# A change to a kernel

A Trainium2 kernel in Tile. Each change is traced through the code before it is run; then its result is given, and at the end why.

## The inputs

From the reference program:

~~~python
kernel_name = 'mk_gnn_resnorm_d1_gnn_r8_99b27d'
_drawn_inputs = setup_inputs
def setup_inputs(seed: int=0):
    np.random.seed(seed)
    _w = jnp.asarray
    def _rec_inputs():
        import jax
        import jax.numpy as jnp
        _gk = jax.random.key(seed)
        x = -0.0003713 + 1 * jax.random.normal(jax.random.fold_in(_gk, 1), (6250, 128), jnp.float32)
        _s = jax.random.randint(jax.random.fold_in(_gk, 2), (100000,), 0, 6250, jnp.int32)
        _d = jax.random.randint(jax.random.fold_in(_gk, 3), (100000,), 0, 6250, jnp.int32)
        _loop = jnp.arange(6250, dtype=jnp.int32)
        src = jnp.concatenate([_s, _d, _loop])
        dst = jnp.concatenate([_d, _s, _loop])
        _o = jnp.argsort(dst, stable=True)
        src = src[_o]
        dst = dst[_o]
        edge_attr_128 = 5.93493e-05 + 1.00006 * jax.random.normal(jax.random.fold_in(_gk, 11), (206250, 128), jnp.float32)
        return (x, src, dst, edge_attr_128)
    x, src, dst, edge_attr_128 = _rec_inputs()
    def _L0_gnn_setup():
        import jax, jax.numpy as jnp
        import numpy as np
        N_NODES = 12500
        N_EDGES = 75000
        HIDDEN = 128
        key = jax.random.key(seed)
        ks = jax.random.split(key, 12)
        s = 0.05
        x = jax.random.normal(ks[0], (N_NODES, HIDDEN), dtype=jnp.float32)
        edge_index = jax.random.randint(ks[1], (2, N_EDGES), 0, N_NODES, dtype=jnp.int64)
        edge_features = jax.random.normal(ks[2], (N_EDGES, HIDDEN), dtype=jnp.float32)
        global_feat = jax.random.normal(ks[3], (1, HIDDEN), dtype=jnp.float32)
        W_c = jax.random.normal(ks[4], (3 * HIDDEN, HIDDEN), dtype=jnp.float32) * s
        b_c = jnp.zeros((HIDDEN,), dtype=jnp.float32)
        W1 = jax.random.normal(ks[5], (HIDDEN, HIDDEN), dtype=jnp.float32) * s
        b1 = jnp.zeros((HIDDEN,), dtype=jnp.float32)
        W2 = jax.random.normal(ks[6], (HIDDEN, HIDDEN), dtype=jnp.float32) * s
        b2 = jnp.zeros((HIDDEN,), dtype=jnp.float32)
        W3 = jax.random.normal(ks[7], (HIDDEN, HIDDEN), dtype=jnp.float32) * s
        b3 = jnp.zeros((HIDDEN,), dtype=jnp.float32)
        return {'x': x, 'edge_index': edge_index, 'edge_features': edge_features, 'global_feat': global_feat, 'W_c': W_c, 'b_c': b_c, 'W1': W1, 'b1': b1, 'W2': W2, 'b2': b2, 'W3': W3, 'b3': b3}
    _L0_gnn_all = _L0_gnn_setup()
    _L0_gnn_in = {k: v for k, v in _L0_gnn_all.items() if k in ('global_feat', 'W_c', 'b_c', 'W1', 'b1', 'W2', 'b2', 'W3', 'b3')}
    del _L0_gnn_all
    return {'x': x, 'src': src, 'dst': dst, 'edge_attr_128': edge_attr_128, 'L0_gnn_global_feat': _L0_gnn_in['global_feat'], 'L0_gnn_W_c': _L0_gnn_in['W_c'], 'L0_gnn_b_c': _L0_gnn_in['b_c'], 'L0_gnn_W1': _L0_gnn_in['W1'], 'L0_gnn_b1': _L0_gnn_in['b1'], 'L0_gnn_W2': _L0_gnn_in['W2'], 'L0_gnn_b2': _L0_gnn_in['b2'], 'L0_gnn_W3': _L0_gnn_in['W3'], 'L0_gnn_b3': _L0_gnn_in['b3']}
def setup_inputs(seed=0):
    import zlib
    import numpy as np
    out = dict(_drawn_inputs(seed))
    spreads = {'L0_gnn_b_c': (0.0, 0.8),
     'L0_gnn_b1': (0.0, 0.8),
     'L0_gnn_b2': (0.0, 0.303),
     'L0_gnn_b3': (0.0, 0.1)}
    factors = {}
    for name, (base, spread) in spreads.items():
        noise = np.random.default_rng([zlib.crc32(name.encode()), seed]).standard_normal(out[name].shape)
        drawn = base * np.exp(spread * noise) if base else spread * noise
        out[name] = jnp.asarray(drawn.astype(out[name].dtype))
    for name, factor in factors.items():
        out[name] = (out[name] * factor).astype(out[name].dtype)
    return out
~~~

## The kernel

This version passes the check below. Lines that stand in the diff are not repeated here, as marked.

~~~python
from contextlib import ExitStack
import concourse.bass as bass
import concourse.tile as tile
from concourse import mybir
from concourse._compat import with_exitstack
F32 = mybir.dt.float32
BF16 = mybir.dt.bfloat16
I32 = mybir.dt.int32
U8 = mybir.dt.uint8
AF = mybir.ActivationFunctionType
ALU = mybir.AluOpType
DVE = mybir.EngineType.DVE
# ... lines 13 to 23 stand in the diff
    tc: tile.TileContext,
    x: bass.AP,
    src: bass.AP,
    edge_attr: bass.AP,
    global_feat: bass.AP,
    w_c: bass.AP,
    b_c: bass.AP,
    w1: bass.AP,
    b1: bass.AP,
    w2: bass.AP,
    b2: bass.AP,
    w3: bass.AP,
    b3: bass.AP,
    out: bass.AP,
):
    nc = tc.nc
    N, D = x.shape
    E = edge_attr.shape[0]
    assert D == P and E >= P
# ... lines 43 to 261 stand in the diff
        away = work.tile([P, 4 * P], F32, name="away")
        nc.scalar.activation(away[:, :w], z_ps[:, :w], AF.Abs, bias=bias)
        nc.scalar.activation(away[:, :w], away[:, :w], AF.Exp, scale=-1.0)
        nc.scalar.activation(away[:, :w], away[:, :w], AF.Ln, bias=ones[:, :1])
        h = work.tile([P, 4 * P], F32, name=name)
        nc.vector.tensor_scalar(h[:, :w], z_ps[:, :w], bias, 0.0, op0=ALU.add, op1=ALU.max)
        nc.vector.tensor_add(h[:, :w], h[:, :w], away[:, :w])
        return h
    def project(wt, rhs, w):
        z_ps = ps.tile([P, 4 * P], F32, name="z_ps", bufs=3)
        nc.tensor.matmul(z_ps[:, :w], wt, rhs, start=True, stop=True)
# ... lines 273 to 278 stand in the diff
                         start=False, stop=True)
        comb = work.tile([P, 4 * P], F32, name="comb")
        nc.scalar.activation(comb[:, :w], comb_ps[:, :w], AF.Identity, bias=c_bias)
        h1 = softplus(project(w_sb["w1"], comb[:, :w], w), cols[:, 1:2], w, "h1")
        h2 = softplus(project(w_sb["w2"], h1[:, :w], w), cols[:, 2:3], w, "h2")
        y = work.tile([P, 4, D], F32, name="y")
        stats = work.tile([P, 4, nc.vector.BN_STATS_DIM], F32, name="stats")
        mv = work.tile([P, 4, nc.vector.BN_AGGR_DIM], F32, name="mv")
        rstd = work.tile([P, 3, 4], F32, name="rstd")
        for q0 in range(0, w, P):
            q, r = q0 // P, min(P, w - q0)
# ... lines 290 to 296 stand in the diff
            if lo == hi:
                continue
            v, g, t = (rstd[:r, i, lo:hi] for i in range(3))
            nc.vector.tensor_scalar(v, mv[:r, lo:hi, 1], EPS, None, op0=ALU.add)
            nc.scalar.activation(g, v, AF.Ln)
            nc.scalar.activation(g, g, AF.Exp, scale=-0.5)
            nc.vector.tensor_mul(t, g, g)
            nc.vector.tensor_mul(t, t, v)
            nc.vector.tensor_scalar(t, t, -0.5, 1.5, op0=ALU.mult, op1=ALU.add)
            nc.vector.tensor_mul(g, g, t)
            for q in range(lo, hi):
                nc.vector.tensor_scalar(y[:r, q, :], y[:r, q, :], mv[:r, q, 0:1],
                                        rstd[:r, 1, q:q + 1], op0=ALU.subtract, op1=ALU.mult)
            m0 = n0 + lo * P
            nc.sync.dma_start(
                out[m0:m0 + (hi - lo) * r, :].rearrange("(b p) d -> p b d", p=r), y[:r, lo:hi, :])
_PRE = "L0_gnn_"
_INS = ["x", "src", "edge_attr_128"] + [
    _PRE + n for n in ("global_feat", "W_c", "b_c", "W1", "b1", "W2", "b2", "W3", "b3")]
def kernel(**inputs):
    import numpy as np
    import concourse.bacc as bacc
    from concourse.bass_utils import run_bass_kernel_spmd
    nc = bacc.Bacc("TRN2", target_bir_lowering=False, num_devices=1)
    arrays, args = {}, []
    for name in _INS:
        a = np.ascontiguousarray(inputs[name])
        arrays[f"in_{name}"] = a
        args.append(nc.dram_tensor(f"in_{name}", a.shape, mybir.dt.from_np(a.dtype),
                                   kind="ExternalInput").ap())
    args.append(nc.dram_tensor("out_0", inputs["x"].shape, F32, kind="ExternalOutput").ap())
    with tile.TileContext(nc) as tc:
        kernel_body(tc, *args)
    r = run_bass_kernel_spmd(nc, [arrays], core_ids=[0])
    return r.results[0]["out_0"]
~~~

## The check

Each version is built for the chip and then run in the instruction-level simulator with its race detector on. The run must end, and the outputs must be finite and agree with the reference within bounds. A version can fail by a data race, a semaphore race, a deadlock, NaN or inf, wrong values, a read of memory that it has not written, or a refusal by the build. The simulator fills memory that was never written with NaN and refuses most reads of bytes that still belong to an earlier tile. Tile gives a tile its slot at its first write; tiles of one tag take their slots in the order in which the code first writes them, while other ready work may be reordered; a deadlock over slots is found when the kernel is built.

## Change 1, to the kernel above

~~~diff
--- before.py
+++ after.py
@@ -13,11 +13,12 @@
 PSUM = bass.MemoryType.PSUM
 P = 128
 LOAD_COLS = 9
-GROUP_COLS = 90
-SUB = 2
-SC = SUB * P
-SC_PER_LOAD = 8
 EPS = 1e-5
+GROUPS = ((64, 1), (192, 2), (384, 2), (384, 2), (288, 2), (144, 2), (92, 1), (64, 1))
+CHUNK_ROWS = 1024
+FILL = 12
+POS_COLS = 8
+ROW_COLS = 64
 @with_exitstack
 def kernel_body(
     ctx: ExitStack,
@@ -43,219 +44,393 @@
     NB = N // P + 1
     T, R = divmod(E, P)
     TC = T + (R > 0)
-    NSC = (E + NB * (SC - 1)) // SC
-    ROWS = NSC * SC
     W = D + 1
+    groups = []
+    c0 = 0
+    for size, sub in GROUPS:
+        c1 = min(TC, c0 + size)
+        if c1 > c0:
+            nsc = ((c1 - c0) * P + NB * (sub * P - 1)) // (sub * P)
+            groups.append((c0, c1, sub, nsc))
+        c0 = c1
+    assert c0 == TC
+    G = len(groups)
+    assert all(nsc * sub * P <= 1 << 16 for _, _, sub, nsc in groups)
+    NSC_MAX = max(g[3] for g in groups)
+    C_MAX = max(g[1] - g[0] for g in groups)
     const = ctx.enter_context(tc.tile_pool(name="const", bufs=1))
-    iota_f = const.tile([P, P], F32, name="iota_f")
-    nc.gpsimd.iota(iota_f, pattern=[[1, P]], base=0, channel_multiplier=0,
+    dram = ctx.enter_context(tc.tile_pool(name="dram", bufs=1, space=bass.MemoryType.DRAM))
+    iota_f = const.tile([P, (G + 1) * P + 1], F32, name="iota_f")
+    nc.gpsimd.iota(iota_f, pattern=[[1, (G + 1) * P + 1]], base=0, channel_multiplier=0,
                    allow_small_or_imprecise_dtypes=True)
     part_f = const.tile([P, 1], F32, name="part_f")
     nc.gpsimd.iota(part_f, pattern=[[0, 1]], base=0, channel_multiplier=1,
                    allow_small_or_imprecise_dtypes=True)
-    ident = const.tile([P, P], F32, name="ident")
-    nc.vector.tensor_scalar(ident, iota_f, part_f, None, op0=ALU.is_equal)
-    after = const.tile([P, P], F32, name="after")
-    nc.vector.tensor_scalar(after, iota_f, part_f, None, op0=ALU.is_gt)
     ones = const.tile([P, P], F32, name="ones")
     nc.vector.memset(ones, 1.0)
-    offs = const.tile([1, NSC], I32, name="offs")
+    ones_h = const.tile([P, P], BF16, name="ones_h")
+    nc.vector.memset(ones_h, 1.0)
+    iota_h = const.tile([P, P], BF16, name="iota_h")
+    nc.vector.tensor_copy(iota_h, iota_f[:, :P])
+    after_h = const.tile([P, P], BF16, name="after_h")
+    nc.vector.tensor_scalar(after_h, iota_f[:, :P], part_f, None, op0=ALU.is_gt)
+    scale_h = const.tile([2, P], BF16, name="scale_h")
+    nc.vector.memset(scale_h, 1.0)
+    nc.vector.memset(scale_h[:1, :], 256.0)
+    ident = const.tile([P, P], F32, name="ident")
+    nc.vector.tensor_scalar(ident, iota_f[:, :P], part_f, None, op0=ALU.is_equal)
     sums_t = const.tile([P, NB * P], F32, name="sums_t")
-    nc.gpsimd.memset(sums_t, 0.0)
+    c_bias = const.tile([P, 1], F32, name="c_bias")
     wc_sb = const.tile([P, 3, D], F32, name="wc_sb")
-    nc.scalar.dma_start(wc_sb, w_c.rearrange("(k p) d -> p k d", p=P))
-    w_sb = {}
-    for name, w in (("w1", w1), ("w2", w2), ("w3", w3)):
-        w_sb[name] = const.tile([P, D], F32, name=f"{name}_sb")
-        nc.scalar.dma_start(w_sb[name], w)
+    w_sb = {n: const.tile([P, D], F32, name=f"{n}_sb") for n in ("w1", "w2", "w3")}
     cols = const.tile([P, 4], F32, name="cols")
-    for i, v in enumerate((b_c, b1, b2, global_feat.rearrange("o d -> (o d)"))):
-        nc.scalar.dma_start(cols[:, i:i + 1], v.rearrange("(p o) -> p o", o=1))
     b3_row = const.tile([1, D], F32, name="b3_row")
-    nc.scalar.dma_start(b3_row, b3.rearrange("(o d) -> o d", o=1))
-    c_bias = const.tile([P, 1], F32, name="c_bias")
-    dram = ctx.enter_context(tc.tile_pool(name="dram", bufs=1, space=bass.MemoryType.DRAM))
-    bucketed = dram.tile([ROWS + NB * SUB * P, W], F32, name="bucketed")
+    x_t = const.tile([P, N], F32, name="x_t")
+    rows_of = [nsc * sub * P for _, _, sub, nsc in groups]
+    place_rows = [rows_of[0]] + [max(rows_of[1 + i::2], default=0) for i in range(2)]
+    places = [dram.tile([r, W], F32, name=f"place{i}") for i, r in enumerate(place_rows) if r]
+    place_of = [0 if g == 0 else 1 + (g - 1) % 2 for g in range(G)]
+    def node_rows_of(pool, engine, n0, n):
+        t = pool.tile([P, 4, D], F32, name="x_sb")
+        if n // P:
+            engine.dma_start(t[:, :n // P, :],
+                             x[n0:n0 + n // P * P, :].rearrange("(b p) d -> p b d", p=P))
+        if n % P:
+            engine.dma_start(t[:n % P, n // P, :], x[n0 + n // P * P:n0 + n, :])
+        return t
     with ExitStack() as phase:
         keep = phase.enter_context(tc.tile_pool(name="keep", bufs=1))
-        scans = phase.enter_context(tc.tile_pool(name="scans", bufs=2))
-        rows_p = phase.enter_context(tc.tile_pool(name="rows", bufs=4))
+        per = phase.enter_context(tc.tile_pool(name="per", bufs=2))
+        hots_p = phase.enter_context(tc.tile_pool(name="in_block", bufs=3))
+        rows_p = phase.enter_context(tc.tile_pool(name="rows", bufs=5))
+        chunks_p = phase.enter_context(tc.tile_pool(name="chunks", bufs=4))
+        hots = phase.enter_context(tc.tile_pool(name="hots", bufs=2))
         ps = phase.enter_context(tc.tile_pool(name="ps", bufs=1, space=PSUM))
         src_i = keep.tile([P, TC], I32, name="src_i")
-        if R:
-            nc.vector.memset(src_i[:, T:TC], 0)
-        nc.sync.dma_start(src_i[:, :T], src[:P * T].rearrange("(p t) -> p t", p=P))
-        if R:
-            nc.sync.dma_start(src_i[:R, T:TC], src[P * T:].rearrange("(p o) -> p o", o=1))
-        ZR = 7
-        zeros = keep.tile([P, ZR * W], F32, name="zeros")
-        nc.gpsimd.memset(zeros, 0.0)
-        tail = (NSC - NB) * SC
-        for r0 in range(tail, ROWS, P * ZR):
-            k = min(ZR, (ROWS - r0) // P)
-            nc.sync.dma_start(
-                bucketed[r0:r0 + P * k, :].rearrange("(p k) c -> p (k c)", p=P),
-                zeros[:, :k * W],
-            )
-        node = keep.tile([P, TC], F32, name="node", tag="t0")
-        wrap = keep.tile([P, TC], F32, name="wrap", tag="t1")
-        nc.vector.tensor_copy(node, src_i)
-        nc.vector.tensor_scalar(wrap, node, 0.0, float(N), op0=ALU.is_lt, op1=ALU.mult)
-        nc.vector.tensor_add(node, node, wrap)
-        nc.vector.tensor_scalar(node, node, -1.0, float(N), op0=ALU.max, op1=ALU.min)
-        nc.vector.tensor_scalar(wrap, node, 0.0, float(N + 1), op0=ALU.is_lt, op1=ALU.mult)
-        nc.vector.tensor_add(src_i, node, wrap)
-        part_i = keep.tile([P, TC], I32, name="part_i", tag="t1")
         block = keep.tile([P, TC], BF16, name="block")
-        nc.vector.tensor_scalar(part_i, src_i, 7, None, op0=ALU.arith_shift_right)
-        nc.vector.tensor_copy(block, part_i)
-        if R:
-            none = keep.tile([P, 1], F32, name="none")
-            nc.vector.tensor_scalar(none, part_f, R - 0.5, 128.0, op0=ALU.is_gt, op1=ALU.mult)
-            nc.vector.tensor_add(block[:, T:TC], block[:, T:TC], none)
-        low_i = keep.tile([P, TC], I32, name="low_i", tag="t0")
         low = keep.tile([P, TC], F32, name="low")
-        nc.vector.tensor_scalar(low_i, src_i, P - 1, None, op0=ALU.bitwise_and)
-        nc.vector.tensor_copy(low, low_i)
-        in_block = keep.tile([P, NB, TC], U8, name="in_block")
-        count = keep.tile([P, NB], F32, name="count")
-        for b in range(NB):
-            nc.vector.tensor_scalar(in_block[:, b, :], block, float(b), None, op0=ALU.is_equal,
-                                    op1=ALU.add, accum_out=count[:, b:b + 1])
-        before_ps = ps.tile([P, NB], F32, name="before_ps")
-        nc.tensor.matmul(before_ps, after, count, start=True, stop=True)
-        total_ps = ps.tile([P, NB], F32, name="total_ps")
-        nc.tensor.matmul(total_ps, ones, count, start=True, stop=True)
-        total = keep.tile([P, NB], F32, name="total")
-        nc.vector.tensor_copy(total, total_ps)
-        size_i = keep.tile([P, NB], I32, name="size_i")
-        nc.vector.tensor_scalar(size_i, total, float(SC - 1), None, op0=ALU.add)
-        nc.vector.tensor_scalar(size_i, size_i, SC.bit_length() - 1, None,
-                                op0=ALU.arith_shift_right)
-        size = keep.tile([P, NB], F32, name="size")
-        nc.vector.tensor_copy(size, size_i)
-        end = keep.tile([P, NB], F32, name="end")
-        nc.vector.tensor_tensor_scan(end, ones[:, :NB], size, 0.0, op0=ALU.mult, op1=ALU.add)
-        start = keep.tile([P, NB], F32, name="start")
-        nc.vector.tensor_sub(start, end, size)
-        nc.vector.tensor_scalar(start, start, float(SC), None, op0=ALU.mult)
-        base = keep.tile([P, NB], F32, name="base")
-        nc.vector.scalar_tensor_tensor(base, start, -1.0, before_ps, op0=ALU.add, op1=ALU.add)
-        pad_f = keep.tile([P, NB, SUB], F32, name="pad_f")
-        pad_end = keep.tile([P, NB], F32, name="pad_end")
-        over = keep.tile([P, NB, SUB], F32, name="over")
-        spare = keep.tile([P, NB, SUB], F32, name="spare")
-        pad_i = keep.tile([P, NB, SUB], I32, name="pad_i")
-        nc.gpsimd.iota(spare, pattern=[[SUB * P, NB], [P, SUB]], base=ROWS, channel_multiplier=1,
-                       allow_small_or_imprecise_dtypes=True)
-        nc.vector.tensor_add(pad_end, start, total)
-        for k in range(SUB):
-            nc.vector.tensor_scalar(pad_f[:, :, k], pad_end, part_f, float(k * P),
-                                    op0=ALU.add, op1=ALU.add)
-            nc.vector.scalar_tensor_tensor(over[:, :, k], end, float(SC), pad_f[:, :, k],
-                                           op0=ALU.mult, op1=ALU.is_le)
-        nc.vector.tensor_sub(spare, spare, pad_f)
-        nc.vector.tensor_mul(spare, spare, over)
-        nc.vector.tensor_add(pad_i, pad_f, spare)
-        end_ps = ps.tile([NB, P], F32, name="end_ps")
-        nc.tensor.transpose(end_ps, end, ident)
-        end_t = keep.tile([NB, 1], F32, name="end_t")
-        nc.vector.tensor_copy(end_t, end_ps[:, :1])
-        chunk_f = keep.tile([NB, NSC], F32, name="chunk_f")
-        nc.gpsimd.iota(chunk_f, pattern=[[1, NSC]], base=0, channel_multiplier=0,
-                       allow_small_or_imprecise_dtypes=True)
-        nc.vector.tensor_scalar(chunk_f, chunk_f, end_t, None, op0=ALU.is_ge)
-        for c0 in range(0, NSC, 512):
-            c1 = min(NSC, c0 + 512)
-            ended = ps.tile([1, 512], F32, name="ended", bufs=2)
-            nc.tensor.matmul(ended[:, :c1 - c0], ones[:NB, :1], chunk_f[:, c0:c1],
-                             start=True, stop=True)
-            nc.vector.tensor_scalar(offs[:, c0:c1], ended[:, :c1 - c0], float(NB - 1), float(P),
-                                    op0=ALU.min, op1=ALU.mult)
-        def scatter(rows, index):
-            s = nc.gpsimd.indirect_dma_start(
-                out=bucketed[:, :], out_offset=bass.IndirectOffsetOnAxis(ap=index, axis=0),
-                in_=rows, in_offset=None)
-            tc.declare_no_dep(s.ins, group="scatter", reason="no two edges have one position")
-            tc.add_to_no_dep_group("scatter", s.ins)
-        for b in range(NB):
-            for k in range(SUB):
-                scatter(zeros[:, :W], pad_i[:, b, k:k + 1])
-        pos_f = keep.tile([P, TC], F32, name="pos_f", tag="t0")
-        nc.vector.memset(pos_f, 0.0)
-        pos = keep.tile([P, TC], I32, name="pos", tag="t1")
-        last = None
-        g0 = 0
-        while g0 < TC:
-            g1 = min(TC, g0 + GROUP_COLS)
-            if TC - g1 <= 1:
-                g1 = TC
-            n = g1 - g0
-            scan = scans.tile([P, NB, GROUP_COLS + 1], F32, name="scan")
-            for b in range(NB):
-                first = base[:, b:b + 1] if last is None else last[0][:, b, last[1] - 1:last[1]]
-                nc.vector.tensor_tensor_scan(scan[:, b, :n], ones[:, :n], in_block[:, b, g0:g1],
-                                             first, op0=ALU.mult, op1=ALU.add)
-                nc.vector.copy_predicated(pos_f[:, g0:g1], in_block[:, b, g0:g1], scan[:, b, :n])
-            last = (scan, n)
-            nc.vector.tensor_copy(pos[:, g0:g1], pos_f[:, g0:g1])
-            for c0 in range(g0, min(g1, T), LOAD_COLS):
-                k = min(LOAD_COLS, min(g1, T) - c0)
-                rows = rows_p.tile([P, LOAD_COLS, W], F32, name="rows")
+        chunk_i = keep.tile([NB, NSC_MAX], F32, name="chunk_i")
+        fill = keep.tile([P, FILL * W], F32, name="fill")
+        def node_codes(c0, c1):
+            n = c1 - c0
+            part = src_i[:, c0:c1]
+            node = per.tile([P, C_MAX], F32, name="node", bufs=1)[:, :n]
+            wrap = per.tile([P, C_MAX], F32, name="wrap", bufs=1)[:, :n]
+            nc.vector.tensor_copy(node, part)
+            nc.vector.tensor_scalar(wrap, node, 0.0, float(N), op0=ALU.is_lt, op1=ALU.mult)
+            nc.vector.tensor_add(node, node, wrap)
+            nc.vector.tensor_scalar(node, node, -1.0, float(N), op0=ALU.max, op1=ALU.min)
+            nc.vector.tensor_scalar(wrap, node, 0.0, float(N + 1), op0=ALU.is_lt, op1=ALU.mult)
+            nc.vector.tensor_add(part, node, wrap)
+            part_i = wrap.bitcast(I32)
+            nc.vector.tensor_scalar(part_i, part, 7, None, op0=ALU.arith_shift_right)
+            nc.vector.tensor_copy(block[:, c0:c1], part_i)
+            if R and c1 == TC:
+                none = keep.tile([P, 1], F32, name="none")
+                nc.vector.tensor_scalar(none, part_f, R - 0.5, 128.0, op0=ALU.is_gt, op1=ALU.mult)
+                nc.vector.tensor_add(block[:, T:TC], block[:, T:TC], none)
+            low_i = node.bitcast(I32)
+            nc.vector.tensor_scalar(low_i, part, P - 1, None, op0=ALU.bitwise_and)
+            nc.vector.tensor_copy(low[:, c0:c1], low_i)
+            for g, (a, b, _, _) in enumerate(groups):
+                a, b = max(a, c0), min(b, c1)
+                if a < b:
+                    nc.vector.tensor_scalar(low[:, a:b], low[:, a:b], float(1 + P * g), None,
+                                            op0=ALU.add)
+        def fill_rows(place, r0, r1):
+            for r in range(r0, r1, P * FILL):
+                k = min(FILL, (r1 - r) // P)
                 nc.sync.dma_start(
+                    places[place][r:r + P * k, :].rearrange("(p k) c -> p (k c)", p=P),
+                    fill[:, :k * W])
+        offs_of, pos_of = {}, {}
+        def positions(g):
+            c0, c1, sub, nsc = groups[g]
+            sc = sub * P
+            steps = []
+            parts = [(a, min(c1, a + P)) for a in range(c0, c1, P)]
+            in_block, n_sb, gb_row = {}, {}, {}
+            n_all = per.tile([P, 4, NB], BF16, name="n_all")
+            pos = per.tile([P, C_MAX], I32, name="pos")
+            pos_of[g] = pos
+            got = {}
+            def count(k):
+                a, b = parts[k]
+                n = b - a
+                ib = hots_p.tile([P, P, NB], BF16, name="ib")
+                in_block[k] = ib
+                nc.vector.tensor_tensor(
+                    ib[:, :n, :], block[:, a:b].unsqueeze(2).to_broadcast([P, n, NB]),
+                    iota_h[:, :NB].unsqueeze(1).to_broadcast([P, n, NB]), op=ALU.is_equal)
+            def count2(k):
+                n = parts[k][1] - parts[k][0]
+                n_ps = ps.tile([P, NB], F32, name="n_ps")
+                for b in range(NB):
+                    nc.tensor.matmul(n_ps[:n, b:b + 1], in_block[k][:, :n, b], ones_h[:, :1],
+                                     start=True, stop=True)
+                nc.scalar.copy(n_all[:n, k, :], n_ps[:n, :])
+            def totals():
+                small = ps.tile([P, 4, P], F32, name="small")
+                for k, (a, b) in enumerate(parts):
+                    nc.tensor.matmul(small[:, 0, :NB], ones_h[:b - a, :], n_all[:b - a, k, :],
+                                     start=(k == 0), stop=(k == len(parts) - 1))
+                size_i = per.tile([P, NB], I32, name="size_i")
+                size = per.tile([P, NB], F32, name="size")
+                end = per.tile([P, NB], F32, name="end")
+                start = per.tile([P, NB], F32, name="start")
+                nc.vector.tensor_scalar(size_i, small[:, 0, :NB], float(sc - 1), None, op0=ALU.add)
+                nc.vector.tensor_scalar(size_i, size_i, sc.bit_length() - 1, None,
+                                        op0=ALU.arith_shift_right)
+                nc.vector.tensor_copy(size, size_i)
+                nc.vector.tensor_tensor_scan(end, ones[:, :NB], size, 0.0,
+                                             op0=ALU.mult, op1=ALU.add)
+                nc.vector.tensor_sub(start, end, size)
+                nc.vector.tensor_scalar(start, start, float(sc), None, op0=ALU.mult)
+                got["start"], got["end"] = start, end
+            def before(k):
+                a, b = parts[k]
+                n = b - a
+                small = ps.tile([P, 4, P], F32, name="small")
+                for q in range(k):
+                    m = parts[q][1] - parts[q][0]
+                    nc.tensor.matmul(small[:n, 0, :NB], ones_h[:m, :n], n_all[:m, q, :],
+                                     start=(q == 0), stop=False)
+                nc.tensor.matmul(small[:n, 0, :NB], after_h[:n, :n], n_all[:n, k, :],
+                                 start=(k == 0), stop=True)
+                gb = per.tile([P, NB], I32, name="gb")
+                nc.vector.tensor_add(gb[:n, :], small[:n, 0, :NB], got["start"][:n, :])
+                half = per.tile([P, 2, NB], I32, name="half")
+                nc.vector.tensor_scalar(half[:n, 0], gb[:n, :], 8, None,
+                                        op0=ALU.arith_shift_right)
+                nc.vector.tensor_scalar(half[:n, 1], gb[:n, :], 255, None, op0=ALU.bitwise_and)
+                half_h = per.tile([P, 2, NB], BF16, name="half_h")
+                nc.vector.tensor_copy(half_h[:n], half[:n])
+                for r0 in range(0, n, ROW_COLS):
+                    r1 = min(n, r0 + ROW_COLS)
+                    row = per.tile([2, ROW_COLS * NB], BF16, name="gb_row")
+                    gb_row[k, r0] = row
+                    for h in range(2):
+                        nc.sync.dma_start(row[h:h + 1, :(r1 - r0) * NB], half_h[r0:r1, h, :])
+            def place(k, j0, j1):
+                a, b = parts[k]
+                m = j1 - j0
+                pr = ps.tile([P, 512], F32, name="pr", bufs=2)
+                ib = in_block[k][:, j0:j1, :].rearrange("p g b -> p (g b)")
+                nc.tensor.matmul(pr[:, :m * NB], after_h, ib, start=True, stop=False)
+                r0 = j0 // ROW_COLS * ROW_COLS
+                nc.tensor.matmul(pr[:, :m * NB], scale_h,
+                                 gb_row[k, r0][:, (j0 - r0) * NB:(j1 - r0) * NB],
+                                 start=False, stop=True)
+                got[k, j0] = pr
+            def place2(k, j0, j1):
+                a, b = parts[k]
+                m = j1 - j0
+                pr = got.pop((k, j0))
+                ib = in_block[k][:, j0:j1, :].rearrange("p g b -> p (g b)")
+                at = per.tile([P, POS_COLS * NB], F32, name="at")
+                nc.vector.tensor_mul(at[:, :m * NB], pr[:, :m * NB], ib)
+                with nc.allow_low_precision("whole numbers below 2^24"):
+                    nc.vector.tensor_reduce(
+                        pos[:, a - c0 + j0:a - c0 + j1],
+                        at[:, :m * NB].rearrange("p (g b) -> p g b", b=NB),
+                        axis=mybir.AxisListType.X, op=ALU.add)
+            def chunk_map():
+                small = ps.tile([P, 4, P], F32, name="small")
+                end_t = per.tile([NB, 1], F32, name="end_t")
+                nc.tensor.transpose(small[:NB, 0, :], got["end"], ident)
+                nc.vector.tensor_copy(end_t, small[:NB, 0, :1])
+                ended = per.tile([NB, NSC_MAX], F32, name="ended")
+                nc.vector.tensor_scalar(ended[:, :nsc], chunk_i[:, :nsc], end_t, None,
+                                        op0=ALU.is_ge)
+                offs = per.tile([1, NSC_MAX], I32, name="offs")
+                offs_of[g] = offs
+                flat = ps.tile([P, 4, P], F32, name="small").rearrange("p a b -> p (a b)")
+                nc.tensor.matmul(flat[:1, :nsc], ones[:NB, :1], ended[:, :nsc],
+                                 start=True, stop=True)
+                nc.vector.tensor_scalar(offs[:, :nsc], flat[:1, :nsc], float(NB - 1), float(P),
+                                        op0=ALU.min, op1=ALU.mult)
+            for k in range(len(parts)):
+                steps.append(lambda k=k: count(k))
+                if k:
+                    steps.append(lambda k=k: count2(k - 1))
+            steps.append(lambda: count2(len(parts) - 1))
+            steps.append(totals)
+            todo = []
+            for k, (a, b) in enumerate(parts):
+                steps.append(lambda k=k: before(k)) if k == 0 else None
+                for j0 in range(0, b - a, POS_COLS):
+                    j1 = min(b - a, j0 + POS_COLS)
+                    steps.append(lambda k=k, j0=j0, j1=j1: place(k, j0, j1))
+                    if todo:
+                        steps.append(todo.pop())
+                    todo.append(lambda k=k, j0=j0, j1=j1: place2(k, j0, j1))
+                    if j0 == 0 and k + 1 < len(parts):
+                        steps.append(lambda k=k: before(k + 1))
+            steps.append(todo.pop())
+            steps.append(chunk_map)
+            return steps
+        def reduce_steps(g):
+            c0, c1, sub, nsc = groups[g]
+            per_load = CHUNK_ROWS // (sub * P)
+            src_rows = places[place_of[g]]
+            code = iota_f[:, 1 + P * g:1 + P * (g + 1)]
+            loads = [(s, min(per_load, nsc - s)) for s in range(0, nsc, per_load)]
+            chunks, hot_of = {}, {}
+            def load(i):
+                s, k = loads[i]
+                t = chunks_p.tile([P, CHUNK_ROWS // P, W], F32, name="chunks")
+                chunks[i] = t
+                nc.sync.dma_start(
+                    t[:, :k * sub].rearrange("p (s j) c -> p s (j c)", j=sub),
+                    src_rows[s * sub * P:(s + k) * sub * P, :].rearrange(
+                        "(s p j) c -> p s (j c)", p=P, j=sub))
+            def match(i):
+                s, k = loads[i]
+                m = k * sub
+                hot = hots.tile([P, CHUNK_ROWS // P, P], F32, name="hot")
+                hot_of[i] = hot
+                nc.vector.tensor_tensor(
+                    hot[:, :m], chunks[i][:, :m, D:W].to_broadcast([P, m, P]),
+                    code.unsqueeze(1).to_broadcast([P, m, P]), op=ALU.is_equal)
+            def total(i):
+                s0, k = loads[i]
+                _, at = nc.values_load_multi_w_load_instructions(
+                    offs_of[g][:, s0:s0 + k], engines=[DVE], min_val=0, max_val=(NB - 1) * P,
+                    skip_runtime_bounds_check_because="it is held under the last block")
+                t, hot = chunks.pop(i), hot_of.pop(i)
+                for s in range(k):
+                    part = ps.tile([P, P], F32, name="part", bufs=3)
+                    for j in range(sub):
+                        nc.tensor.matmul(part, t[:, s * sub + j, :D], hot[:, s * sub + j],
+                                         start=(j == 0), stop=(j == sub - 1))
+                    here = sums_t[:, bass.ds(at[s], P)]
+                    nc.vector.tensor_add(here, here, part)
+            steps = []
+            n = len(loads)
+            for i in range(min(2, n)):
+                steps.append(lambda i=i: load(i))
+            for i in range(n + 1):
+                def one(i=i):
+                    if i + 2 < n:
+                        load(i + 2)
+                    if i < n:
+                        match(i)
+                    if i:
+                        total(i - 1)
+                steps.append(one)
+            return steps
+        def node_rows():
+            steps = []
+            def bias():
+                small = ps.tile([P, 4, P], F32, name="turned")
+                nc.tensor.matmul(small[:, 0, :1], wc_sb[:, 2, :], cols[:, 3:4],
+                                 start=True, stop=True)
+                nc.vector.tensor_add(c_bias, small[:, 0, :1], cols[:, 0:1])
+            def turn(b0):
+                n0, n1 = b0 * P, min(N, (b0 + 4) * P)
+                x_sb = node_rows_of(per, nc.sync, n0, n1 - n0)
+                turned = ps.tile([P, 4, P], F32, name="turned")
+                for b in range(b0, -(-n1 // P)):
+                    r = min(P, N - b * P)
+                    nc.tensor.transpose(turned[:, b - b0, :r], x_sb[:r, b - b0, :], ident[:r, :r])
+                nc.scalar.copy(x_t[:, n0:n1], turned.rearrange("p b n -> p (b n)")[:, :n1 - n0])
+            steps.append(bias)
+            for b0 in range(0, -(-N // P), 4):
+                steps.append(lambda b0=b0: turn(b0))
+            return steps
+        pieces = []
+        for g, (a, b, _, _) in enumerate(groups):
+            for c in range(a, min(b, T), LOAD_COLS):
+                pieces.append((g, c, min(LOAD_COLS, min(b, T) - c), P))
+            if R and b == TC:
+                pieces.append((g, T, 1, R))
+        rows_at = {}
+        def load_rows(i):
+            if i >= len(pieces):
+                return
+            g, c, k, r = pieces[i]
+            rows = rows_p.tile([P, LOAD_COLS, W], F32, name="rows")
+            rows_at[i] = rows
+            if r == P:
+                nc.scalar.dma_start(
                     rows[:, :k, :D],
-                    edge_attr[:P * T, :].rearrange("(p t) d -> p t d", p=P)[:, c0:c0 + k, :])
-                nc.scalar.copy(rows[:, :k, D:W], low[:, c0:c0 + k].unsqueeze(2))
-                for j in range(k):
-                    scatter(rows[:, j, :], pos[:, c0 + j:c0 + j + 1])
-            g0 = g1
-        if R:
-            rows = rows_p.tile([P, LOAD_COLS, W], F32, name="rows")
-            nc.sync.dma_start(rows[:R, 0, :D], edge_attr[P * T:, :])
-            nc.scalar.copy(rows[:R, 0, D:W], low[:R, T:TC])
-            scatter(rows[:R, 0, :], pos[:R, T:TC])
-    xs = ctx.enter_context(tc.tile_pool(name="xs", bufs=1))
-    x_sb = xs.tile([P, NB, D], F32, name="x_sb")
-    nc.scalar.dma_start(x_sb[:, :N // P, :], x[:N // P * P, :].rearrange("(b p) d -> p b d", p=P))
-    if N % P:
-        nc.scalar.dma_start(x_sb[:N % P, N // P, :], x[N // P * P:, :])
-    x_t = xs.tile([P, N], F32, name="x_t")
-    with ExitStack() as phase:
-        chunks_p = phase.enter_context(tc.tile_pool(name="chunks", bufs=4))
-        hots = phase.enter_context(tc.tile_pool(name="hots", bufs=6))
-        ps = phase.enter_context(tc.tile_pool(name="ps", bufs=4, space=PSUM))
-        ps_x = phase.enter_context(tc.tile_pool(name="ps_x", bufs=2, space=PSUM))
-        bias_ps = ps_x.tile([P, 4, P], F32, name="turned")
-        nc.tensor.matmul(bias_ps[:, 0, :1], wc_sb[:, 2, :], cols[:, 3:4], start=True, stop=True)
-        nc.vector.tensor_add(c_bias, bias_ps[:, 0, :1], cols[:, 0:1])
-        for b0 in range(0, NB, 4):
-            n0, n1 = b0 * P, min(N, (b0 + 4) * P)
-            if n0 >= n1:
-                break
-            turned = ps_x.tile([P, 4, P], F32, name="turned")
-            for b in range(b0, -(-n1 // P)):
-                r = min(P, N - b * P)
-                nc.tensor.transpose(turned[:, b - b0, :r], x_sb[:r, b, :], ident[:r, :r])
-            nc.scalar.copy(x_t[:, n0:n1], turned.rearrange("p b n -> p (b n)")[:, :n1 - n0])
-        for s0 in range(0, NSC, SC_PER_LOAD):
-            k = min(SC_PER_LOAD, NSC - s0)
-            chunks = chunks_p.tile([P, SC_PER_LOAD, SUB, W], F32, name="chunks")
-            nc.sync.dma_start(
-                chunks[:, :k].rearrange("p s j c -> p s (j c)"),
-                bucketed[s0 * SC:(s0 + k) * SC, :].rearrange("(s p j) c -> p s (j c)", p=P, j=SUB))
-            _, at = nc.values_load_multi_w_load_instructions(
-                offs[:, s0:s0 + k], engines=[DVE], min_val=0, max_val=(NB - 1) * P,
-                skip_runtime_bounds_check_because="it is held under the last block on the chip")
-            for s in range(k):
-                part = ps.tile([P, P], F32, name="part")
-                for j in range(SUB):
-                    hot = hots.tile([P, P], F32, name="hot")
-                    nc.vector.tensor_scalar(hot, iota_f, chunks[:, s, j, D:W], None,
-                                            op0=ALU.is_equal)
-                    nc.tensor.matmul(part, chunks[:, s, j, :D], hot,
-                                     start=(j == 0), stop=(j == SUB - 1))
-                here = sums_t[:, bass.ds(at[s], P)]
-                nc.vector.tensor_add(here, here, part)
+                    edge_attr[:P * T, :].rearrange("(p t) d -> p t d", p=P)[:, c:c + k, :])
+            else:
+                nc.scalar.dma_start(rows[:r, 0, :D], edge_attr[P * T:, :])
+        def code_rows(i):
+            if i >= len(pieces):
+                return
+            g, c, k, r = pieces[i]
+            nc.scalar.copy(rows_at[i][:r, :k, D:W], low[:r, c:c + k].unsqueeze(2))
+        def scatter_rows(i):
+            g, c, k, r = pieces[i]
+            rows = rows_at.pop(i)
+            dst = places[place_of[g]][:rows_of[g], :]
+            for j in range(k):
+                at = pos_of[g][:r, c - groups[g][0] + j:c - groups[g][0] + j + 1]
+                s = nc.gpsimd.indirect_dma_start(
+                    out=dst, out_offset=bass.IndirectOffsetOnAxis(ap=at, axis=0),
+                    in_=rows[:r, j, :], in_offset=None)
+                tc.declare_no_dep(s.ins, group="scatter",
+                                  reason="no two edges of a group have one position")
+                tc.add_to_no_dep_group("scatter", s.ins)
+        ET = mybir.EngineType
+        with tc.manual_schedule(engines={ET.PE, ET.DVE, ET.Activation, ET.SP}):
+            if R:
+                nc.vector.memset(src_i[:, T:TC], 0)
+            nc.vector.memset(fill, -1.0)
+            c1 = groups[0][1]
+            by_part = src[:P * T].rearrange("(p t) -> p t", p=P)
+            nc.scalar.dma_start(src_i[:, :c1], by_part[:, :c1])
+            nc.scalar.dma_start(src_i[:, c1:T], by_part[:, c1:])
+            if R:
+                nc.scalar.dma_start(src_i[:R, T:TC], src[P * T:].rearrange("(p o) -> p o", o=1))
+            fill_rows(0, 0, rows_of[0])
+            nc.gpsimd.iota(chunk_i, pattern=[[1, NSC_MAX]], base=0, channel_multiplier=0,
+                           allow_small_or_imprecise_dtypes=True)
+            nc.gpsimd.memset(sums_t, 0.0)
+            for i in range(3):
+                load_rows(i)
+            node_codes(0, c1)
+            for i in range(2):
+                code_rows(i)
+            for step in positions(0):
+                step()
+            if G > 1:
+                fill_rows(1, 0, rows_of[1])
+            nc.scalar.dma_start(wc_sb, w_c.rearrange("(k p) d -> p k d", p=P))
+            for name, w in (("w1", w1), ("w2", w2), ("w3", w3)):
+                nc.scalar.dma_start(w_sb[name], w)
+            for i, v in enumerate((b_c, b1, b2, global_feat.rearrange("o d -> (o d)"))):
+                nc.scalar.dma_start(cols[:, i:i + 1], v.rearrange("(p o) -> p o", o=1))
+            nc.scalar.dma_start(b3_row, b3.rearrange("(o d) -> o d", o=1))
+            for a, b, _, _ in groups[1:]:
+                node_codes(a, b)
+            i = 0
+            for g in range(G):
+                mine = [q for q in range(len(pieces)) if pieces[q][0] == g]
+                prep = positions(g + 1) if g + 1 < G else []
+                sums = reduce_steps(g - 1) if g else []
+                other = node_rows() if g == min(2, G - 1) else []
+                if g == 0 and G > 2:
+                    fill_rows(1, rows_of[1], place_rows[1])
+                if g == 1 and G > 2:
+                    fill_rows(2, 0, place_rows[2])
+                done = [0, 0, 0]
+                for q in mine:
+                    load_rows(i + 3)
+                    code_rows(i + 2)
+                    scatter_rows(i)
+                    i += 1
+                    share = (q - mine[0] + 1) / len(mine)
+                    for w, (todo, s) in enumerate(((prep, min(1.0, share * 1.15)), (sums, share),
+                                                   (other, share))):
+                        upto = int(round(len(todo) * s))
+                        for step in todo[done[w]:upto]:
+                            step()
+                        done[w] = upto
+            for step in reduce_steps(G - 1):
+                step()
     work = ctx.enter_context(tc.tile_pool(name="work", bufs=2))
     ps = ctx.enter_context(tc.tile_pool(name="ps_mlp", bufs=2, space=PSUM))
     def softplus(z_ps, bias, w, name):
@@ -273,6 +448,7 @@
         return z_ps
     for n0 in range(0, N, 4 * P):
         w = min(4 * P, N - n0)
+        x_sb = node_rows_of(work, nc.scalar, n0, w)
         comb_ps = ps.tile([P, 4 * P], F32, name="comb_ps")
         nc.tensor.matmul(comb_ps[:, :w], wc_sb[:, 0, :], x_t[:, n0:n0 + w], start=True, stop=False)
         nc.tensor.matmul(comb_ps[:, :w], wc_sb[:, 1, :], sums_t[:, n0:n0 + w],
@@ -290,7 +466,7 @@
             y_ps = ps.tile([P, D], F32, name="y_ps")
             nc.tensor.matmul(y_ps[:r, :], h2[:, q0:q0 + r], w_sb["w3"], start=True, stop=False)
             nc.tensor.matmul(y_ps[:r, :], ones[:1, :r], b3_row, start=False, stop=True)
-            nc.vector.tensor_add(y[:r, q, :], y_ps[:r, :], x_sb[:r, n0 // P + q, :])
+            nc.vector.tensor_add(y[:r, q, :], y_ps[:r, :], x_sb[:r, q, :])
             nc.vector.bn_stats(stats[:r, q, :], y[:r, q, :])
             nc.vector.bn_aggr(mv[:r, q, :], stats[:r, q, :])
         for lo, hi, r in ((0, w // P, P), (w // P, -(-w // P), w % P)):
~~~

### Trace

1. Hunks in the diff's order.
 - Constants: `GROUPS` of (columns, sub), `FILL`, `POS_COLS`, `ROW_COLS` replace the single bucketing.
 - Body: eight groups. Three DRAM places (`place0..2`). Pools `keep`, `per` (bufs=2), `in_block` (3), `rows` (5), `chunks` (4), `hots` (2). PSUM tags `n_ps`, `small`, `pr` (2), `part` (3), `turned`.
 - Positions now come from bf16 matmuls instead of scans, in step lists `positions`, `reduce_steps`, `node_rows`, interleaved under `tc.manual_schedule` for PE, DVE, Activation and SP.
 - MLP: `x_sb` is reloaded per 512 nodes and indexed by `q`.

2. Sizes. N=6250, so NB=49. E=206250, so T=1611, R=42, TC=1612. The `GROUPS` columns sum to 64+192+384+384+288+144+92+64=1612, so `assert c0 == TC` holds and G=8. The nsc values are 112, 144, 240, 240, 192, 120, 140, 112. The largest group has 240*256=61440 rows, under 65536. Both asserts close.

3. PSUM. `n_ps` 1, `small` 1, `pr` 2, `part` 3, `turned` 1: exactly 8 banks. `pr` uses 8*49=392 columns and `flat` 240, each inside 512. SBUF is about 60 KB const, 23 KB keep, 34 KB per, 38 KB `ib`, 23 KB rows, 17 KB chunks and 8 KB hots, near 203,000 bytes against about 212,800 usable. It fits by about 10 KB.

4. Position values. `n_all` holds counts up to 128, exact in bf16. `gb` is split by shift 8 and mask 255, so each half is at most 255, exact in bf16. `scale_h` has 256 in row 0 and 1 in row 1, and `gb_row` row 0 is the high half, so `pr` is rows before in the column plus the group base. `at` keeps the one matching block. The values close. The 49 matmuls with `start=True` into one `n_ps` bank accumulate nothing; by the Trainium skill's PSUM page the flag clears bits, not data, so earlier columns survive.

5. Stale rows. Place 1 serves groups 1, 3, 5, 7 with only one fill. Is an old row summed again? `low` gets `1 + P*g`, and `code` compares against `iota_f[:, 1+P*g : 1+P*(g+1)]`. Codes of other groups and the fill of -1.0 match nothing, and the stale features are finite. This closes.

6. Scatter order. Group 3 writes place 1 after group 1's chunk loads in program order. `declare_no_dep` covers scatter against scatter, while the loads lie between the two sets of scatters and remain tracked. No race is evident.

7. Slots under a held order. With PE, DVE, Activation and SP each held to written order, a first write must not wait on a reader that sits behind it. `rows`: pieces i to i+3 are live, 4 of 5 slots. `ib`: at most 3 parts, all read within one `positions` call. `pos`: group g+1's tile takes group g-1's slot, whose scatters are already written. Those three close. `gb_row` and `offs` need counting.

8. `gb_row`. `before(k)` makes one tile per 64 columns: `row = per.tile([2, ROW_COLS * NB], BF16, name="gb_row")`, with two slots. `before(1)` is appended straight after `place(0, 0)`. Its tiles (1,0) and (1,64) therefore need the slots of (0,0) and (0,64), whose last reads are `place(0,56)` and `place(0,120)`, further on. Is this fatal? The writer is `nc.sync.dma_start` on SP, while the readers are on PE. PE can go on if nothing on PE or DVE needs a later SP instruction. In loop g=0, `sums` is empty, so that loop drains.

9. Loop g=1 by hand. `prep = positions(2)` with 3 parts has 6 count steps, 1 totals, 3 before, 48 place, 48 place2 and 1 chunk_map: 107 steps. `sums = reduce_steps(0)` has 14 loads, so 2+15=17 steps. `mine` has 22 pieces. Prep advances to round(5.593q), sums to round(0.773q), prep first within each piece.
 - Prep index 8 is `place(0,0)`, 9 is `before(1)`, 10 is `place(0,8)`, 11 is `place2(0,0)`; `place(0,8m)` is 8+2m, so `place(0,120)` is 38.
 - q=1: prep to 6, sums to 1: `load(0)` on SP.
 - q=2: prep to 11: `before(1)` puts its gb_row DMAs on SP. Then sums to 2: `load(1)` sits behind them on SP.
 - q=4: prep to 22, sums to 3: `one(0)`, with `match(0)` satisfied by `load(0)`.
 - q=5: prep to 28, sums to 4: `one(1)` puts `match(1)` on DVE, which needs `load(1)`.
 - q=6 and q=7: prep to 34, then 39. Only here is `place(0,120)` written.

10. Does PE reach `place(0,120)` without DVE passing `match(1)`? `pr` has two slots. `place(0,88)` (index 30) needs the slot of `place(0,72)`, freed by `place2(0,72)` at index 29, which is in q=6 on DVE behind `match(1)`. So PE stops before `place(0,120)`. The ring is: the SP DMA for tile (1,64) waits for the slot of (0,64); that waits for `place(0,120)` on PE; that waits for `place2` on DVE; that sits behind `match(1)`; that waits for `load(1)`, behind the SP DMA. SP is held to written order, so SP cannot pass it.

11. `offs`, independently. `offs = per.tile([1, NSC_MAX], I32, name="offs")` also has two slots. `offs` of group 2 takes group 0's slot and is written by DVE in `chunk_map`, prep index 106, run at q=20 (share 0.909*1.15>1). Sums at q=20 is only at 15 of 17. Steps 15 and 16 hold `total(12)` and `total(13)`, which read `offs_of[0]` on DVE after that write. DVE's held order puts the write before the reads that must free its slot: a second ring on one engine.

12. Could the hold be loose enough to reorder? The body of `manual_schedule` is not printed; its name and engine set say that these four keep the written order. Only a scheduler free to depart from that order would escape.

13. Remaining hunk. `x_sb[:r, q, :]` matches `node_rows_of(work, nc.scalar, n0, w)`: the last block has w=106, written at `t[:106, 0, :]`. It closes.

14. Weighing. Values, banks, space and stale rows close. Two slot rings remain: `gb_row` in loop g=1 is met first, and `offs` near the end of the same loop is a cycle within DVE alone. Both follow from fixed counts rather than timing, so the forecast is a deadlock over slots, found at the build.

Verdict before the run: it deadlocks (chance of passing: 8 in 100).

### Result

The version deadlocked.

~~~text
DeadlockException: Deadlock detected!
Tile part_1445 (needed by I-1446, InstMatmult from kernel.py::304) is waiting for a slot of tag 'part' (without tag= or offset=, a tile's tag is its name) of pool 'ps' (bufs=3); all of that tag's slots are held by part_1436, part_1439, part_1442.
Tile gb_row_1262 (needed by I-1263, InstDMACopy from kernel.py::213) is waiting for a slot of tag 'gb_row' (without tag= or offset=, a tile's tag is its name) of pool 'per' (bufs=2); all of that tag's slots are held by gb_row_1243, gb_row_1259.
If the tiles on a line above must be live at the same time, raise bufs= for their tag or give some of them another tag.
  line 504, in kernel: with tile.TileContext(nc) as tc:
~~~

## Trying a fix

Steps 8 to 10 found this: gb_row_1262 lacks one of 2 slots, held by gb_row_1243 and gb_row_1259. The part line is the same ring: part_1445 waits while three held parts need adds behind match(1). Step 11's offs slip is mended too.

~~~diff
--- before.py
+++ after.py
@@ -208,5 +208,5 @@
                 for r0 in range(0, n, ROW_COLS):
                     r1 = min(n, r0 + ROW_COLS)
-                    row = per.tile([2, ROW_COLS * NB], BF16, name="gb_row")
+                    row = per.tile([2, ROW_COLS * NB], BF16, name="gb_row", bufs=3)
                     gb_row[k, r0] = row
                     for h in range(2):
@@ -243,5 +243,5 @@
                 nc.vector.tensor_scalar(ended[:, :nsc], chunk_i[:, :nsc], end_t, None,
                                         op0=ALU.is_ge)
-                offs = per.tile([1, NSC_MAX], I32, name="offs")
+                offs = per.tile([1, NSC_MAX], I32, name="offs", bufs=3)
                 offs_of[g] = offs
                 flat = ps.tile([P, 4, P], F32, name="small").rearrange("p a b -> p (a b)")
@@ -265,5 +265,5 @@
                         steps.append(todo.pop())
                     todo.append(lambda k=k, j0=j0, j1=j1: place2(k, j0, j1))
-                    if j0 == 0 and k + 1 < len(parts):
+                    if j0 == ROW_COLS and k + 1 < len(parts):
                         steps.append(lambda k=k: before(k + 1))
             steps.append(todo.pop())
~~~

After place(k, 64) the tile (k, 0) has had its last read, so (k, 64) and the two next tiles fill exactly three slots. Every part before the last has 128 columns, so before(k + 1) is always written. Three offs cover groups g-1, g and g+1. The slots add 6272 and 960 bytes to about 203,700, giving about 210,950 of about 212,800. The tight space and a fault hidden behind the deadlock are the risks left. Chance of passing: 82 in 100.

The patched version passed the check.

The patched version passed, so the slot rings are gone for the check; it was not run on a chip. The patch cures the fault: later row copies for the next part, plus a third slot. It gives up about half of their lead, since seven `place` steps instead of fifteen stand between the copies and `place(k + 1, 0)`, and it takes 7232 bytes more. "fill exactly three slots" is an upper bound: a last part of 64, 32 or 16 columns brings one tile. No run tested the `offs` hunk alone.

## Why change 1 failed

The rule, from the code and the message: under `tc.manual_schedule` the instructions that free a tile's slot must not wait, through data, slots or held order, for the tile's first write or for an instruction held behind that write on its engine. Before the change no block held the order, `offs` was one constant tile, and `gb_row` did not exist.

On a chip. The build stops while the instructions are being ordered, so no program exists and nothing reaches a chip.

The trace in hindsight. The forecast before the run was right. Steps 8 and 9 decided it: the `gb_row` copy on SP ahead of `load(1)`. Step 10's link "that waits for `place2` on DVE" is a true dependency and closes a ring too, but step 10 overlooks where PE in fact stops: `total(0)`, written in `one(1)` at q=5, stops PE first, on its fourth `part` tile behind the DVE adds; `place(0,88)`, index 30, is not written until q=6.
Step 12 rested on the unseen body of `manual_schedule`; the deadlock bears out that the order is held. Step 11's `offs` ring was not run as its own failure; the patched version removes it with `bufs=3`.

To carry over. When a tile is first written early in a held engine order, find the last use of the old tile in its slot. If that use is written later, follow every engine on its path, PSUM slots included: it deadlocks only if the path comes back to the new write or to something held behind it. In loop g=0 the tile (1,0) also waits for a later `place`, and the path does not come back.
